# A change to a kernel

A Trainium2 kernel in Tile for eight cores. Each change is traced through the code before it is run; then its result is given, and at the end why.

## The inputs

From the reference program:

~~~python
kernel_name = 'mk_audio_tower_d1_tok_audfeat2048_r4_5bfe39'
~~~

The reference program's inputs, by name, type and shape, before any split over the cores:

~~~text
x: bfloat16 [64, 750, 1]
L0_tok_W: bfloat16 [512, 128]
L0_tok_b: bfloat16 [512]
L0_attn_Wq: bfloat16 [512, 512]
L0_attn_Wk: bfloat16 [512, 128]
L0_attn_Wv: bfloat16 [512, 128]
L0_attn_Wo: bfloat16 [512, 512]
L0_ffn_gate_w: bfloat16 [8, 512]
L0_ffn_gate_bias: bfloat16 [8]
L0_ffn_shared_gw: bfloat16 [1408, 512]
L0_ffn_shared_dw: bfloat16 [512, 704]
L0_ffn_up_w: bfloat16 [8, 704, 512]
L0_ffn_down_w: bfloat16 [8, 512, 352]
~~~

## The kernel

This version passes the check below.

~~~python
import numpy as np
import concourse.bass as bass
import concourse.tile as tile
from concourse import mybir
F32 = mybir.dt.float32
BF = mybir.dt.bfloat16
ACT = mybir.ActivationFunctionType
ALU = mybir.AluOpType
AX = mybir.AxisListType
CORES = ("core_a", "core_b", "hbm")
T = 80
NB = 8
NP = 10
C = 512
EPS = 1e-5
GROUPS = [list(range(8))]
HSC = 88
CH = [(0, 48), (48, 32)]
WARM = (28, 4, 4, 2, 6, 4, 5, 3, 12, 9)
SCALE = float(1.0 / np.sqrt(32.0))
def input_shard_spec():
    return {
        "x": (CORES, None, None),
        "L0_ffn_up_w": (CORES, None, None),
        "L0_ffn_down_w": (CORES, None, None),
    }
def _np_bf(a):
    import ml_dtypes
    return np.ascontiguousarray(a, dtype=np.float32).astype(ml_dtypes.bfloat16)
def _consts():
    ident = np.eye(128, dtype=np.float32)
    ones = np.ones((128, 128), np.float32)
    rot = np.zeros((128, 128), np.float32)
    for r in range(128):
        rot[r ^ 16, r] = 1.0
    negid = -np.eye(128, T, dtype=np.float32)
    b = np.arange(T) // NP
    mask = np.zeros((128, T), np.float32)
    mask[:T] = np.where(b[:, None] == b[None, :], 0.0, -1e30)
    rep = np.zeros((128, 4, 128), np.float32)
    for n in range(4):
        for g in range(4):
            for d in range(32):
                rep[32 * n + d, n, 32 * g + d] = 1.0
    cb = np.concatenate([ident, ones, rot], axis=1)
    ind = (np.arange(NB)[:, None] == b[None, :]).astype(np.float32)
    oi = np.ones((128, T), np.float32)
    oi[T:T + NB] = ind
    cb2 = np.concatenate([negid, mask, rep.reshape(128, 512), oi], axis=1)
    bm = np.tile(-1e30 * (1.0 - ind), (1, 16))
    freqs = 1.0 / 10000.0 ** (np.arange(0, 32, 2, dtype=np.float32) / 32)
    emb = np.outer(np.arange(NP, dtype=np.float32), freqs)
    cos = np.concatenate([np.cos(emb), np.cos(emb)], -1)
    sin = np.concatenate([-np.sin(emb), np.sin(emb)], -1)
    cosT = np.tile(np.tile(cos, (NB, 1)).T, (4, 1))
    sinT = np.tile(np.tile(sin, (NB, 1)).T, (4, 1))
    cf = np.concatenate([cosT, sinT], axis=1).astype(np.float32)
    sel = np.zeros((8, 8, 128), np.float32)
    for e in range(8):
        sel[e, e, :] = 1.0
    return cb, cb2, cf, sel, bm
def kernel(tc, ins, outs):
    nc = tc.nc
    with tc.sbuf_pool(name="sb", bufs=1) as sb, tc.psum_pool(name="ps", bufs=1) as ps:
        with tc.manual_schedule(
            engines={mybir.EngineType.PE, mybir.EngineType.Activation, mybir.EngineType.DVE}
        ):
            _body(tc, nc, sb, ps, ins, outs[0])
def _body(tc, nc, sb, ps, ins, out):
    x = ins["x"]
    tokW, tokb = ins["L0_tok_W"], ins["L0_tok_b"]
    Wq, Wk, Wv, Wo = (ins["L0_attn_W" + s] for s in "qkvo")
    gw, gb = ins["L0_ffn_gate_w"], ins["L0_ffn_gate_bias"]
    sgw, sdw = ins["L0_ffn_shared_gw"], ins["L0_ffn_shared_dw"]
    upw, dnw = ins["L0_ffn_up_w"], ins["L0_ffn_down_w"]
    cb_np, cb2_np, cf_np, sel_np, bm_np = _consts()
    cb_d = nc.inline_tensor(_np_bf(cb_np), name="const_bf")
    cb2_d = nc.inline_tensor(_np_bf(cb2_np), name="const_bf2")
    cf_d = nc.inline_tensor(cf_np, name="const_f32")
    bm_d = nc.inline_tensor(_np_bf(bm_np), name="const_bm")
    sel_d = nc.inline_tensor(_np_bf(sel_np), name="const_sel")
    mm = nc.tensor.matmul
    def B(i, shape, dt, name):
        return ps.tile(shape, dt, tag="B%d" % i, name=name)
    wz = sb.tile([128, 512], BF, name="wz")
    nc.vector.memset(wz[:], 0.0)
    wT = sb.tile([128, 1, C], BF, name="wT")
    nc.sync.dma_start_transpose(wT[:], tokW[:, :])
    wT = wT[:, 0, :]
    cb = sb.tile([128, 384], BF, name="cb")
    bt = sb.tile([1, C], BF, name="bt")
    nc.scalar.dma_start(out=bt[:], in_=tokb[:].rearrange("(o f) -> o f", o=1))
    nc.scalar.dma_start(out=cb[:, 0:128], in_=cb_d[:, 0:128])
    nc.scalar.dma_start(out=cb[:, 128:384], in_=cb_d[:, 128:384])
    ident, ones, rot = cb[:, 0:128], cb[:, 128:256], cb[:, 256:384]
    nc.scalar.preload_act_table_set("natural_log_exp_and_others")
    xt = sb.tile([T, 128], BF, name="xt")
    xf = x[:, :, :].flatten()
    xap = bass.AP(tensor=xf.tensor, offset=xf.offset, ap=[[750, NB], [64, NP], [1, 128]])
    nc.gpsimd.dma_start(out=xt[:], in_=xap)
    wk = sb.tile([128, 4, 128], BF, name="wk")
    nc.sync.dma_start(out=wk[:], in_=Wk[:, :].rearrange("(p k) f -> p k f", k=4))
    wq = sb.tile([128, 4, C], BF, name="wq")
    nc.sync.dma_start(out=wq[:], in_=Wq[:, :].rearrange("(p k) f -> p k f", k=4))
    cf = sb.tile([128, 160], F32, name="cf")
    nc.sync.dma_start(out=cf[:], in_=cf_d[:, :])
    cosT, sinT = cf[:, 0:T], cf[:, T:2 * T]
    cb2 = sb.tile([128, 752], BF, name="cb2")
    nc.sync.dma_start(out=cb2[:], in_=cb2_d[:, :])
    negid, mask, oi = cb2[:, 0:80], cb2[:, 80:160], cb2[:T + NB, 672:752]
    bd = sb.tile([T + NB, 4, 4, T], BF, name="bd")
    nc.sync.dma_start(out=bd[T:T + NB, :, :, :].rearrange("p g n t -> p (g n t)"), in_=bm_d[:, :])
    wv = sb.tile([128, 4, 128], BF, name="wv")
    nc.sync.dma_start(out=wv[:], in_=Wv[:, :].rearrange("(p k) f -> p k f", k=4))
    wo = sb.tile([128, 4, C], BF, name="wo")
    for n in range(4):
        nc.sync.dma_start(
            out=wo[32 * n:32 * n + 32, :, :],
            in_=Wo[128 * n:128 * n + 128, :].rearrange("(g d) c -> d g c", g=4),
        )
    gwn = sb.tile([8, C], BF, name="gwn")
    nc.gpsimd.dma_start(out=gwn[:], in_=gw[:, :])
    gbb = sb.tile([T, 8], BF, name="gbb")
    nc.gpsimd.dma_start(out=gbb[:], in_=gb[:].partition_broadcast(T))
    upT = sb.tile([128, 4, 704], BF, name="upT")
    nc.sync.dma_start_transpose(upT[:], upw[0, :, :])
    dT = sb.tile([128, 3, C], BF, name="dT")
    nc.sync.dma_start_transpose(dT[:, 0:2, :], dnw[0, :, 0:256])
    nc.sync.dma_start_transpose(dT[:, 2:3, :], dnw[0, :, 224:352])
    sgT = sb.tile([128, 4, 1408], BF, name="sgT")
    nc.sync.dma_start_transpose(sgT[:], sgw[:, :])
    pid = nc.sync.partition_id()
    sdn = sb.tile([128, 4, HSC], BF, name="sdn")
    nc.sync.dma_start(out=sdn[:], in_=sdw[:, :].rearrange("(m p) h -> p m h", m=4)[:, :, bass.ds(pid * HSC, HSC)])
    sel = sb.tile([8, 128], BF, name="sel")
    nc.sync.dma_start(out=sel[:], in_=sel_d[bass.ds(pid, 1), :, :].rearrange("o p f -> (o p) f"))
    nc.gpsimd.memset(dT[0:32, 2, :], 0.0)
    epst = sb.tile([128, 1], F32, name="epst")
    nc.gpsimd.memset(epst[:], EPS)
    io = sb.tile([T, 8], F32, name="io")
    nc.gpsimd.iota(io[:], pattern=[[1, 8]], base=0, channel_multiplier=0, allow_small_or_imprecise_dtypes=True)
    def heat(t, n, w=128):
        for _ in range(n):
            mm(t[:, 0:w], lhsT=wz[:, 0:128], rhs=wz[:, 0:w], start=True, stop=True)
    warm = B(0, [128, 512], F32, "warm")
    heat(warm, WARM[0])
    tp = B(1, [128, T], BF, "tp")
    nc.tensor.transpose(tp[:], xt[:], ident[:T, :T])
    junk = sb.tile([128, C], BF, name="junk")
    junk2 = sb.tile([1, C], BF, name="junk2")
    nmb = sb.tile([1, 1], F32, name="nmb")
    bc = sb.tile([1, C], BF, name="bc")
    nc.scalar.activation(junk2[:], bt[:], ACT.Identity, scale=-1.0 / C, accum_out=nmb[:])
    def centre(dst, src, nm):
        m_ = sb.tile([128, 1], F32, name="nm" + nm)
        nc.vector.tensor_scalar(junk[:], src, -1.0 / C, 0.0, op0=ALU.mult, op1=ALU.add, accum_out=m_[:])
        nc.vector.tensor_scalar(dst, src, m_[:], None, op0=ALU.add)
    wTc = sb.tile([128, C], BF, name="wTc")
    centre(wTc[:], wT, "w")
    xT = sb.tile([128, T], BF, name="xT")
    nc.vector.tensor_copy(xT[:], tp[:])
    nc.vector.tensor_scalar(bc[:], bt[:], nmb[:], None, op0=ALU.add)
    def embed(dst, w, bias, ms, last, step=False):
        def cols(t, m):
            return t.rearrange("p (q f) -> p f q", f=4)[:, m, :] if step else t[:, 128 * m:128 * m + 128]
        for i, m in enumerate(ms):
            mm(dst[:, i, :], lhsT=cols(bias, m), rhs=ones[0:1, :T], start=(i == 0), stop=False)
        for i, m in enumerate(ms):
            mm(dst[:, i, :], lhsT=cols(w, m), rhs=xT[:], start=False, stop=(last and i == len(ms) - 1))
    heat(warm, WARM[1])
    gwp = B(7, [128, 4, 8], BF, "gwp")
    for k in range(4):
        nc.tensor.transpose(gwp[:, k, :], gwn[:, 128 * k:128 * k + 128], ident[:8, :8])
    hp = [B(2 + i, [128, 2, T], F32, "hp%d" % i) for i in range(2)]
    for i in range(2):
        embed(hp[i], wTc[:], bc[:], (2 * i, 2 * i + 1), True, True)
    gwT = sb.tile([128, 4, 8], BF, name="gwT")
    nc.vector.tensor_copy(gwT[:], gwp[:])
    hc = sb.tile([128, 4, T], BF, name="hc")
    nc.vector.tensor_copy(hc[:, 0:2, :], hp[0][:])
    nc.scalar.copy(hc[:, 2:4, :], hp[1][:])
    heat(warm, WARM[2])
    kp = B(5, [128, T], F32, "kp")
    for k in range(4):
        mm(kp[:], lhsT=wk[:, k, :], rhs=hc[:, k, :], start=(k == 0), stop=(k == 3))
    sq = sb.tile([128, 4, T], BF, name="sq")
    nc.scalar.activation(sq[:, 0:2, :], hc[:, 0:2, :], ACT.Square)
    nc.vector.tensor_tensor(sq[:, 2:4, :], hc[:, 2:4, :], hc[:, 2:4, :], op=ALU.mult)
    kb = sb.tile([128, T], BF, name="kb")
    nc.vector.tensor_copy(kb[:], kp[:])
    ss = B(7, [128, T], F32, "ss")
    for k in range(4):
        mm(ss[:], lhsT=ones, rhs=sq[:, k, :], start=(k == 0), stop=(k == 3))
    kr = B(6, [128, T], F32, "kr")
    mm(kr[:], lhsT=rot, rhs=kb[:], start=True, stop=True)
    rb = sb.tile([128, T], F32, name="rb")
    nc.scalar.activation(rb[:], ss[:], ACT.Ln, scale=1.0 / C, bias=epst[:])
    nc.scalar.activation(rb[:], rb[:], ACT.Exp, scale=-0.5)
    qp = B(4, [128, 4, T], F32, "qp")
    heat(warm, WARM[3])
    for n in range(4):
        for k in range(4):
            mm(qp[:, n, :], lhsT=wq[:, k, 128 * n:128 * n + 128], rhs=hc[:, k, :],
               start=(n == 0 and k == 0), stop=(n == 3 and k == 3))
    qb = sb.tile([128, 4, T], BF, name="qb")
    nc.scalar.copy(qb[:], qp[:])
    cs_ = sb.tile([128, 2, T], BF, name="cs_")
    nc.vector.tensor_tensor(cs_[:, 0, :], cosT, rb[:], op=ALU.mult)
    nc.vector.tensor_tensor(cs_[:, 1, :], sinT, rb[:], op=ALU.mult)
    kt = sb.tile([128, 3, T], BF, name="kt")
    nc.vector.tensor_tensor(kt[:, 0, :], kb[:], cs_[:, 0, :], op=ALU.mult)
    nc.vector.tensor_tensor(kt[:, 1, :], kr[:], cs_[:, 1, :], op=ALU.mult)
    nc.vector.tensor_tensor(kt[:, 2, :], kt[:, 0, :], kt[:, 1, :], op=ALU.add)
    heat(warm, WARM[4])
    qr = B(5, [128, 4, T], F32, "qr")
    mm(qr[:], lhsT=rot, rhs=qb[:], start=True, stop=True)
    krp = B(6, [128, 4, T], F32, "krp")
    for n in range(4):
        mm(krp[:, n, :], lhsT=cb2[:, 160 + 128 * n:288 + 128 * n], rhs=kt[:, 2, :], start=(n == 0), stop=(n == 3))
    sc1 = B(7, [T, 1], F32, "sc1")
    for k in range(4):
        mm(sc1[:], lhsT=sq[:, k, :], rhs=ones[:, 0:1], start=(k == 0), stop=(k == 3))
    heat(warm, WARM[5])
    maskb = mask[:T].unsqueeze(1).to_broadcast([T, 4, T])
    S = [B(i, [T, 4, T], F32, "S%d" % i) for i in range(4)]
    for g in range(4):
        mm(S[g][:], lhsT=ident[:T, :T], rhs=maskb, start=True, stop=False)
    kT = sb.tile([128, 4, T], BF, name="kT")
    nc.scalar.copy(kT[:], krp[:])
    q1 = sb.tile([128, 4, T], BF, name="q1")
    q2 = sb.tile([128, 4, T], BF, name="q2")
    qT = sb.tile([128, 4, T], BF, name="qT")
    nc.vector.tensor_tensor(q1[:], qb[:], cs_[:, 0:1, :].to_broadcast([128, 4, T]), op=ALU.mult)
    nc.vector.tensor_tensor(q2[:], qr[:], cs_[:, 1:2, :].to_broadcast([128, 4, T]), op=ALU.mult)
    nc.vector.tensor_tensor(qT[:], q1[:], q2[:], op=ALU.add)
    rc = sb.tile([T, 1], F32, name="rc")
    nc.scalar.activation(rc[:], sc1[:], ACT.Ln, scale=1.0 / C, bias=epst[:T])
    nc.scalar.activation(rc[:], rc[:], ACT.Exp, scale=-0.5)
    for n in range(4):
        for g in range(4):
            r = slice(32 * g, 32 * g + 32)
            mm(S[g][:, n, :], lhsT=qT[r, n, :], rhs=kT[r, n, :], start=False, stop=(n == 3))
    vp = B(7, [T, 128], F32, "vp")
    for k in range(4):
        mm(vp[:], lhsT=hc[:, k, :], rhs=wv[:, k, :], start=(k == 0), stop=(k == 3))
    v = sb.tile([T, 128], BF, name="v")
    nc.scalar.activation(v[:], vp[:], ACT.Copy, scale=rc[:])
    ST = [B((4, 5, 6, 7)[g], [T, 4, T], F32, "ST%d" % g) for g in range(4)]
    for n in range(4):
        for g in range(4):
            r = slice(32 * g, 32 * g + 32)
            mm(ST[g][:, n, :], lhsT=kT[r, n, :], rhs=qT[r, n, :], start=(n == 0), stop=False)
    negb = negid[:T].unsqueeze(1).to_broadcast([T, 4, T])
    mx = [sb.tile([T, 4], BF, name="mx%d" % g) for g in range(4)]
    def row_max(g):
        nc.vector.reduce_max(mx[g][:], S[g][:], axis=AX.X)
    def diag(g, eng):
        eng.tensor_tensor(bd[:T, g, :, :], negb, mx[g][:].unsqueeze(2).to_broadcast([T, 4, T]), op=ALU.mult)
    row_max(0)
    diag(0, nc.gpsimd)
    row_max(1)
    row_max(2)
    diag(1, nc.vector)
    diag(2, nc.gpsimd)
    row_max(3)
    diag(3, nc.vector)
    woc = sb.tile([128, 4, C], BF, name="woc")
    for g in range(4):
        centre(woc[:, g, :], wo[:, g, :], "o%d" % g)
    z_ps = B(0, [128, 4, T], F32, "z_ps")
    y_ps = B(1, [128, 4, T], F32, "y_ps")
    h2 = [B(2 + i, [128, 2, T], F32, "h2%d" % i) for i in range(2)]
    pT = sb.tile([T, 4, 4, T], BF, name="pT")
    rz = sb.tile([128, 4, T], F32, name="rz")
    yT = sb.tile([128, 4, T], BF, name="yT")
    def probs(g):
        mm(ST[g][:], lhsT=oi, rhs=bd[:, g, :, :], start=False, stop=True)
        nc.scalar.activation(pT[:, g, :, :], ST[g][:], ACT.Exp, scale=SCALE)
    def values(gs):
        for n in range(4):
            rows = slice(32 * n, 32 * n + 32)
            mm(z_ps[rows, gs, :], lhsT=ones[:T, 0:32], rhs=pT[:, gs, n, :], start=True, stop=True)
        for n in range(4):
            rows = slice(32 * n, 32 * n + 32)
            mm(y_ps[rows, gs, :], lhsT=v[:, rows], rhs=pT[:, gs, n, :], start=True, stop=True)
    def normalise(gs):
        nc.scalar.activation(rz[:, gs, :], z_ps[:, gs, :], ACT.Ln)
        nc.scalar.activation(rz[:, gs, :], rz[:, gs, :], ACT.Exp, scale=-1.0)
    def heat3(t, n):
        for _ in range(n):
            mm(t[:], lhsT=wz[:, 0:128], rhs=wz[:, 0:t.shape[1] * t.shape[2]].rearrange("p (a b) -> p a b", a=t.shape[1]), start=True, stop=True)
    lo, hi = slice(0, 2), slice(2, 4)
    heat3(z_ps, WARM[6])
    probs(0)
    for i in range(2):
        embed(h2[i], wTc[:], bc[:], (2 * i, 2 * i + 1), False)
    probs(1)
    heat3(z_ps, WARM[7])
    probs(2)
    values(lo)
    probs(3)
    normalise(lo)
    sp = B(4, [128, 4, T], F32, "sp")
    embed(sp, wT, bt[:], range(4), False)
    values(hi)
    normalise(hi)
    ss2 = B(5, [128, T], F32, "ss2")
    heat(ss2, WARM[8], T)
    nc.vector.tensor_tensor(yT[:, lo, :], y_ps[:, lo, :], rz[:, lo, :], op=ALU.mult)
    nc.vector.tensor_tensor(yT[:, hi, :], y_ps[:, hi, :], rz[:, hi, :], op=ALU.mult)
    sq2 = sb.tile([128, 4, T], BF, name="sq2")
    for m in range(4):
        for g in range(4):
            mm(h2[m // 2][:, m % 2, :], lhsT=woc[:, g, 128 * m:128 * m + 128], rhs=yT[:, g, :],
               start=False, stop=(g == 3 and m % 2 == 1))
        if m % 2:
            nc.scalar.activation(sq2[:, m - 1:m + 1, :], h2[m // 2][:], ACT.Square)
    for m in range(2):
        for g in range(4):
            mm(sp[:, m, :], lhsT=wo[:, g, 128 * m:128 * m + 128], rhs=yT[:, g, :], start=False, stop=False)
    for k in range(4):
        mm(ss2[:], lhsT=ones, rhs=sq2[:, k, :], start=(k == 0), stop=(k == 3))
    rb2 = sb.tile([128, T], F32, name="rb2")
    nc.scalar.activation(rb2[:], ss2[:], ACT.Ln, scale=1.0 / C, bias=epst[:])
    nc.scalar.activation(rb2[:], rb2[:], ACT.Exp, scale=-0.5)
    for m in range(2, 4):
        for g in range(4):
            mm(sp[:, m, :], lhsT=wo[:, g, 128 * m:128 * m + 128], rhs=yT[:, g, :], start=False, stop=(g == 3 and m == 3))
    hot = B(7, [128, 512], F32, "hot")
    heat(hot, WARM[9])
    xg, ot, rcv, fsb, ev = [], [], [], [], []
    mine = sb.tile([128, T // 16, 4, 16], BF, name="mine")
    for c, (c0, tn) in enumerate(CH):
        xg.append(sb.tile([128, 8, 4 * tn], BF, name="xg%d" % c))
        ot.append(sb.tile([128, 8, 4, tn], BF, name="ot%d" % c))
        rcv.append(sb.tile([128, 8, 4 * tn], BF, name="rcv%d" % c))
        fsb.append(sb.tile([tn, C], BF, name="fsb%d" % c))
        ev.append(sb.tile([tn, 8, C], BF, name="ev%d" % c))
    wm = sb.tile([8, T], BF, name="wm")
    shr = sb.tile([HSC, 8, T], BF, name="shr")
    wg = sb.tile([8, 8, T], BF, name="wg")
    nch = len(CH)
    idf = sb.tile([8, 8], F32, name="idf")
    nc.vector.tensor_copy(idf[:], ident[:8, :8])
    base = sb.tile([128, 4, T], F32, name="base")
    with tc.collective(
        replica_groups=GROUPS,
        shared_outs=[t[:] for t in xg + rcv + ev + [wg, shr]],
        sems=3 * nch + 2,
    ) as cc:
        for c, (c0, tn) in enumerate(CH):
            us = slice(c0 // 16, (c0 + tn) // 16)
            for i in range(2):
                nc.vector.tensor_tensor(
                    mine[:, us, 2 * i:2 * i + 2, :].rearrange("p u k t -> p k u t"),
                    h2[i][:, :, c0:c0 + tn].rearrange("p k (u t) -> p k u t", t=16),
                    rb2[:, c0:c0 + tn].rearrange("p (u t) -> p u t", t=16).unsqueeze(1).to_broadcast([128, 2, tn // 16, 16]),
                    op=ALU.mult,
                )
            inc = cc.remote_dma_broadcast_einops(
                xg[c][:], mine[:, us, :, :].rearrange("p u k t -> p (u k t)"), remote_sem=cc.sems[c],
                repeat="R p f -> S p R f",
            )
            cc.wait_inc(cc.sems[c], inc, acquire=[xg[c][:]])
        lp = B(5, [8, T], F32, "lp")
        for k in range(4):
            mm(lp[:], lhsT=gwT[:, k, :], rhs=mine[:, :, k, :], start=(k == 0), stop=(k == 3))
        lT = sb.tile([8, T], F32, name="lT")
        nc.scalar.activation(lT[:], lp[:], ACT.Exp, scale=-1.0)
        nc.scalar.preload_act_table_set("silu_and_others")
        lq = B(5, [T, 8], F32, "lq")
        nc.tensor.transpose(lq[:], lT[:], idf[:])
        shh = sb.tile([HSC, 8, T], BF, name="shh")
        sgs = sb.tile([HSC, 8, T], BF, name="sgs")
        for q, (bg, bu) in enumerate(((6, 2), (7, 3))):
            pg, pu = B(bg, [HSC, 4, T], F32, "pg"), B(bu, [HSC, 4, T], F32, "pu")
            for dst, o0 in ((pg, 704), (pu, 0)):
                for i in range(4):
                    o = o0 + HSC * (4 * q + i)
                    for k in range(4):
                        mm(dst[:, i, :], lhsT=sgT[:, k, o:o + HSC], rhs=mine[:, :, k, :], start=(k == 0), stop=(k == 3))
            h = slice(4 * q, 4 * q + 4)
            nc.scalar.activation(sgs[:, h, :], pg[:], ACT.Silu)
            if q == 0:
                sc = sb.tile([T, 8], F32, name="sc")
                nc.vector.tensor_scalar_add(sc[:], lq[:], 1.0)
                nc.vector.reciprocal(sc[:], sc[:])
                sl = sb.tile([T, 8], F32, name="sl")
                nc.vector.tensor_tensor(sl[:], sc[:], gbb[:], op=ALU.add)
                m8 = sb.tile([T, 8], F32, name="m8")
                i8 = sb.tile([T, 8], mybir.dt.uint32, name="i8")
                nc.vector.max(m8[:], sl[:])
                nc.vector.max_index(i8[:], m8[:], sl[:])
            nc.vector.tensor_tensor(shh[:, h, :], pu[:], sgs[:, h, :], op=ALU.mult)
        fi = sb.tile([T, 2], F32, name="fi")
        nc.vector.tensor_copy(fi[:], i8[:, 0:2])
        w1 = sb.tile([T, 8], F32, name="w1")
        w2 = sb.tile([T, 8], F32, name="w2")
        sm = sb.tile([T, 1], F32, name="sm")
        nc.vector.scalar_tensor_tensor(w1[:], io[:], fi[:, 0:1], sc[:], op0=ALU.is_equal, op1=ALU.mult)
        nc.vector.scalar_tensor_tensor(w2[:], io[:], fi[:, 1:2], sc[:], op0=ALU.is_equal, op1=ALU.mult)
        nc.vector.scalar_tensor_tensor(w1[:], w1[:], 1.0, w2[:], op0=ALU.mult, op1=ALU.add, accum_out=sm[:])
        nc.vector.reciprocal(sm[:], sm[:])
        wb = sb.tile([T, 8], BF, name="wb")
        nc.vector.tensor_scalar_mul(wb[:], w1[:], sm[:])
        sinc = cc.remote_dma_broadcast_einops(
            shr[:], shh[:], remote_sem=cc.sems[3 * nch + 1], rearrange="R p S f -> S p R f"
        )
        cc.wait_inc(cc.sems[3 * nch + 1], sinc, acquire=[shr[:]])
        sdp = B(6, [HSC, C], BF, "sdp")
        dl = sb.tile([HSC, C], BF, name="dl")
        for m in range(4):
            nc.tensor.transpose(sdp[:, 128 * m:128 * m + 128], sdn[:, m, :], ident)
        nc.scalar.copy(dl[:], sdp[:])
        hs = {}
        def send_weights():
            wtp = B(5, [8, T], BF, "wtp")
            nc.tensor.transpose(wtp[:], wb[:], ident[:T, :T])
            nc.vector.tensor_copy(wm[:], wtp[:])
            winc = cc.remote_dma_broadcast_einops(wg[:], wm[:], remote_sem=cc.sems[3 * nch], repeat="R p f -> S p R f")
            cc.wait_inc(cc.sems[3 * nch], winc, acquire=[wg[:]])
        nb = [0]
        TILES = [0, 128, 224]
        def ffn_up(c, j):
            c0, tn = CH[c]
            o = TILES[j]
            xr = xg[c][:].rearrange("p r (u k t) -> p (r u) k t", k=4, t=16)
            b = nb[0] % 2
            nb[0] += 1
            gp = B((0, 2)[b], [128, 8 * tn], F32, "gp")
            g3 = gp[:].rearrange("p (q t) -> p q t", t=16)
            sg = sb.tile([128, 8 * tn], BF, name="sg%d_%d" % (c, j))
            hh = sb.tile([128, 8 * tn], BF, name="hh%d_%d" % (c, j))
            hs.setdefault(c, {})[j] = hh
            up = B((1, 3)[b], [128, 8 * tn], F32, "up")
            u3 = up[:].rearrange("p (q t) -> p q t", t=16)
            for k in range(4):
                mm(g3, lhsT=upT[:, k, o:o + 128], rhs=xr[:, :, k, :], start=(k == 0), stop=(k == 3))
            for k in range(4):
                mm(u3, lhsT=upT[:, k, 352 + o:480 + o], rhs=xr[:, :, k, :], start=(k == 0), stop=(k == 3))
            nc.scalar.activation(sg[:], gp[:], ACT.Silu)
            if c in wbc:
                weigh(sg, c, j)
            else:
                late.setdefault(c, []).append(j)
            nc.vector.tensor_tensor(hh[:], up[:], sg[:], op=ALU.mult)
        def weigh(h, c, j):
            nc.vector.tensor_tensor(h[:], h[:], wbc[c][:].rearrange("p r t -> p (r t)"), op=ALU.mult)
        def scale(c):
            for j in late.pop(c, []):
                weigh(hs[c][j], c, j)
        wbc, late = {}, {}
        def route(c):
            c0, tn = CH[c]
            wps = B(5, [128, 8, tn], F32, "wps")
            mm(wps[:], lhsT=sel[:], rhs=wg[:, :, c0:c0 + tn], start=True, stop=True)
            wbc[c] = sb.tile([128, 8, tn], BF, name="wbc%d" % c)
            nc.scalar.copy(wbc[c][:], wps[:])
        nd = [0]
        def ffn_down(c, m, banks=(6, 7)):
            c0, tn = CH[c]
            dp = B(banks[nd[0] % len(banks)], [128, 8, tn], F32, "dp")
            nd[0] += 1
            dpf = dp[:].rearrange("p r t -> p (r t)")
            cs = slice(128 * m, 128 * m + 128)
            mm(dp[:], lhsT=dl[:, cs], rhs=shr[:, :, c0:c0 + tn], start=True, stop=False)
            for j in range(3):
                mm(dpf, lhsT=dT[:, j, cs], rhs=hs[c][j][:], start=False, stop=(j == 2))
            if m % 2:
                nc.vector.tensor_copy(ot[c][:, :, m, :], dp[:])
            else:
                nc.scalar.copy(ot[c][:, :, m, :], dp[:])
        def send(c):
            inc = cc.remote_dma_broadcast_einops(
                rcv[c][:], ot[c][:].rearrange("p r k t -> p r (k t)"), remote_sem=cc.sems[nch + c],
                rearrange="R p S f -> S p R f",
            )
            cc.wait_inc(cc.sems[nch + c], inc, acquire=[rcv[c][:]])
        def finish(c):
            c0, tn = CH[c]
            es = B(4, [128, 4 * tn], F32, "es")
            for r in range(8):
                mm(es[:], lhsT=ident, rhs=rcv[c][:, r, :], start=(r == 0), stop=(r == 7))
            ssb = sb.tile([128, 4, tn], BF, name="ssb%d" % c)
            nc.vector.tensor_tensor(ssb[:], es[:].rearrange("p (k t) -> p k t", k=4), base[:, :, c0:c0 + tn], op=ALU.add)
            fp = [B(b, [tn, 256], BF, "fp") for b in (5, 4)]
            for m in range(4):
                nc.tensor.transpose(fp[m // 2][:, 128 * (m % 2):128 * (m % 2) + 128], ssb[:, m, :], ident)
            nc.scalar.copy(fsb[c][:, 0:256], fp[0][:])
            nc.vector.tensor_copy(fsb[c][:, 256:512], fp[1][:])
            inc = cc.remote_dma_broadcast_einops(
                ev[c][:], fsb[c][:], remote_sem=cc.sems[2 * nch + c], repeat="R p f -> S p R f"
            )
            cc.wait_inc(cc.sems[2 * nch + c], inc, acquire=[ev[c][:]])
            nc.sync.dma_start(
                out=out[:, :, :].rearrange("(r b) n f -> (b n) r f", r=8)[c0:c0 + tn], in_=ev[c][:]
            )
        def rest():
            nc.scalar.copy(base[:], sp[:])
        ffn_up(0, 0)
        ffn_up(0, 1)
        send_weights()
        ffn_up(0, 2)
        rest()
        route(0)
        ffn_up(1, 0)
        route(1)
        scale(0)
        ffn_up(1, 1)
        scale(1)
        ffn_down(0, 0)
        ffn_up(1, 2)
        ffn_down(0, 1)
        ffn_down(0, 2)
        ffn_down(0, 3)
        send(0)
        ffn_down(1, 0, (6, 7, 0, 1))
        ffn_down(1, 1, (6, 7, 0, 1))
        ffn_down(1, 2, (6, 7, 0, 1))
        ffn_down(1, 3, (6, 7, 0, 1))
        send(1)
        finish(0)
        finish(1)
~~~

## The check

Each version is built for the chip and then run in the instruction-level simulator with its race detector on. The run must end, and the outputs must be finite and agree with the reference within bounds. A version can fail by a data race, a semaphore race, a deadlock, NaN or inf, wrong values, a read of memory that it has not written, or a refusal by the build. The simulator fills memory that was never written with NaN and refuses most reads of bytes that still belong to an earlier tile. Tile gives a tile its slot at its first write; tiles of one tag take their slots in the order in which the code first writes them, while other ready work may be reordered; a deadlock over slots is found when the kernel is built.

## Change 1, to the kernel above

~~~diff
--- before.py
+++ after.py
@@ -14,9 +14,10 @@
 C = 512
 EPS = 1e-5
 GROUPS = [list(range(8))]
-HSC = 88
+HSW = 124
+HSO = 116
 CH = [(0, 48), (48, 32)]
-WARM = (28, 4, 4, 2, 6, 4, 5, 3, 12, 9)
+WARM = (25, 4, 4, 2, 2, 2, 0, 0, 10, 9)
 SCALE = float(1.0 / np.sqrt(32.0))
 def input_shard_spec():
     return {
@@ -87,13 +88,12 @@
     wT = sb.tile([128, 1, C], BF, name="wT")
     nc.sync.dma_start_transpose(wT[:], tokW[:, :])
     wT = wT[:, 0, :]
-    cb = sb.tile([128, 384], BF, name="cb")
     bt = sb.tile([1, C], BF, name="bt")
     nc.scalar.dma_start(out=bt[:], in_=tokb[:].rearrange("(o f) -> o f", o=1))
-    nc.scalar.dma_start(out=cb[:, 0:128], in_=cb_d[:, 0:128])
-    nc.scalar.dma_start(out=cb[:, 128:384], in_=cb_d[:, 128:384])
+    nc.scalar.preload_act_table_set("natural_log_exp_and_others")
+    cb = sb.tile([128, 384], BF, name="cb")
+    nc.sync.dma_start(out=cb[:], in_=cb_d[:, :])
     ident, ones, rot = cb[:, 0:128], cb[:, 128:256], cb[:, 256:384]
-    nc.scalar.preload_act_table_set("natural_log_exp_and_others")
     xt = sb.tile([T, 128], BF, name="xt")
     xf = x[:, :, :].flatten()
     xap = bass.AP(tensor=xf.tensor, offset=xf.offset, ap=[[750, NB], [64, NP], [1, 128]])
@@ -109,12 +109,11 @@
     nc.sync.dma_start(out=cb2[:], in_=cb2_d[:, :])
     negid, mask, oi = cb2[:, 0:80], cb2[:, 80:160], cb2[:T + NB, 672:752]
     bd = sb.tile([T + NB, 4, 4, T], BF, name="bd")
-    nc.sync.dma_start(out=bd[T:T + NB, :, :, :].rearrange("p g n t -> p (g n t)"), in_=bm_d[:, :])
     wv = sb.tile([128, 4, 128], BF, name="wv")
     nc.sync.dma_start(out=wv[:], in_=Wv[:, :].rearrange("(p k) f -> p k f", k=4))
     wo = sb.tile([128, 4, C], BF, name="wo")
     for n in range(4):
-        nc.sync.dma_start(
+        (nc.sync if n < 2 else nc.gpsimd).dma_start(
             out=wo[32 * n:32 * n + 32, :, :],
             in_=Wo[128 * n:128 * n + 128, :].rearrange("(g d) c -> d g c", g=4),
         )
@@ -122,19 +121,24 @@
     nc.gpsimd.dma_start(out=gwn[:], in_=gw[:, :])
     gbb = sb.tile([T, 8], BF, name="gbb")
     nc.gpsimd.dma_start(out=gbb[:], in_=gb[:].partition_broadcast(T))
+    nc.gpsimd.dma_start(out=bd[T:T + NB, :, :, :].rearrange("p g n t -> p (g n t)"), in_=bm_d[:, :])
+    sgT = sb.tile([128, 4, 1408], BF, name="sgT")
+    nc.sync.dma_start_transpose(sgT[:], sgw[:, :])
     upT = sb.tile([128, 4, 704], BF, name="upT")
     nc.sync.dma_start_transpose(upT[:], upw[0, :, :])
-    dT = sb.tile([128, 3, C], BF, name="dT")
-    nc.sync.dma_start_transpose(dT[:, 0:2, :], dnw[0, :, 0:256])
-    nc.sync.dma_start_transpose(dT[:, 2:3, :], dnw[0, :, 224:352])
-    sgT = sb.tile([128, 4, 1408], BF, name="sgT")
-    nc.sync.dma_start_transpose(sgT[:], sgw[:, :])
+    dT = sb.tile([128, 2, C], BF, name="dT")
+    nc.sync.dma_start_transpose(dT[:], dnw[0, :, 0:256])
+    dn3 = sb.tile([128, 4, 96], BF, name="dn3")
+    nc.sync.dma_start(out=dn3[:], in_=dnw[0, :, 256:352].rearrange("(m p) h -> p m h", m=4))
     pid = nc.sync.partition_id()
-    sdn = sb.tile([128, 4, HSC], BF, name="sdn")
-    nc.sync.dma_start(out=sdn[:], in_=sdw[:, :].rearrange("(m p) h -> p m h", m=4)[:, :, bass.ds(pid * HSC, HSC)])
+    sdn = sb.tile([128, 4, HSW], BF, name="sdn")
+    nc.sync.dma_start(
+        out=sdn[:], in_=sdw[:, :].rearrange("(m p) h -> p m h", m=4)[:, :, bass.ds((pid % 6) * HSO, HSW)]
+    )
     sel = sb.tile([8, 128], BF, name="sel")
     nc.sync.dma_start(out=sel[:], in_=sel_d[bass.ds(pid, 1), :, :].rearrange("o p f -> (o p) f"))
-    nc.gpsimd.memset(dT[0:32, 2, :], 0.0)
+    shh = sb.tile([HSW, 8, T], BF, name="shh")
+    nc.gpsimd.memset(shh[:], 0.0)
     epst = sb.tile([128, 1], F32, name="epst")
     nc.gpsimd.memset(epst[:], EPS)
     io = sb.tile([T, 8], F32, name="io")
@@ -211,7 +215,13 @@
     nc.vector.tensor_tensor(kt[:, 0, :], kb[:], cs_[:, 0, :], op=ALU.mult)
     nc.vector.tensor_tensor(kt[:, 1, :], kr[:], cs_[:, 1, :], op=ALU.mult)
     nc.vector.tensor_tensor(kt[:, 2, :], kt[:, 0, :], kt[:, 1, :], op=ALU.add)
-    heat(warm, WARM[4])
+    maskb = mask[:T].unsqueeze(1).to_broadcast([T, 4, T])
+    S = {}
+    def score_mask(g):
+        S[g] = B(g, [T, 4, T], F32, "S%d" % g)
+        mm(S[g][:], lhsT=ident[:T, :T], rhs=maskb, start=True, stop=False)
+    score_mask(1)
+    score_mask(2)
     qr = B(5, [128, 4, T], F32, "qr")
     mm(qr[:], lhsT=rot, rhs=qb[:], start=True, stop=True)
     krp = B(6, [128, 4, T], F32, "krp")
@@ -220,11 +230,8 @@
     sc1 = B(7, [T, 1], F32, "sc1")
     for k in range(4):
         mm(sc1[:], lhsT=sq[:, k, :], rhs=ones[:, 0:1], start=(k == 0), stop=(k == 3))
-    heat(warm, WARM[5])
-    maskb = mask[:T].unsqueeze(1).to_broadcast([T, 4, T])
-    S = [B(i, [T, 4, T], F32, "S%d" % i) for i in range(4)]
-    for g in range(4):
-        mm(S[g][:], lhsT=ident[:T, :T], rhs=maskb, start=True, stop=False)
+    score_mask(3)
+    score_mask(0)
     kT = sb.tile([128, 4, T], BF, name="kT")
     nc.scalar.copy(kT[:], krp[:])
     q1 = sb.tile([128, 4, T], BF, name="q1")
@@ -256,6 +263,12 @@
         nc.vector.reduce_max(mx[g][:], S[g][:], axis=AX.X)
     def diag(g, eng):
         eng.tensor_tensor(bd[:T, g, :, :], negb, mx[g][:].unsqueeze(2).to_broadcast([T, 4, T]), op=ALU.mult)
+    woc = sb.tile([128, 4, C], BF, name="woc")
+    wom = sb.tile([128, 4], F32, name="wom")
+    junk3 = sb.tile([128, C], BF, name="junk3")
+    for g in range(1, 4):
+        nc.scalar.activation(junk3[:], wo[:, g, :], ACT.Identity, scale=-1.0 / C, accum_out=wom[:, g:g + 1])
+    centre(woc[:, 0, :], wo[:, 0, :], "o0")
     row_max(0)
     diag(0, nc.gpsimd)
     row_max(1)
@@ -264,9 +277,8 @@
     diag(2, nc.gpsimd)
     row_max(3)
     diag(3, nc.vector)
-    woc = sb.tile([128, 4, C], BF, name="woc")
-    for g in range(4):
-        centre(woc[:, g, :], wo[:, g, :], "o%d" % g)
+    for g in range(1, 4):
+        nc.vector.tensor_scalar(woc[:, g, :], wo[:, g, :], wom[:, g:g + 1], None, op0=ALU.add)
     z_ps = B(0, [128, 4, T], F32, "z_ps")
     y_ps = B(1, [128, 4, T], F32, "y_ps")
     h2 = [B(2 + i, [128, 2, T], F32, "h2%d" % i) for i in range(2)]
@@ -290,15 +302,15 @@
         for _ in range(n):
             mm(t[:], lhsT=wz[:, 0:128], rhs=wz[:, 0:t.shape[1] * t.shape[2]].rearrange("p (a b) -> p a b", a=t.shape[1]), start=True, stop=True)
     lo, hi = slice(0, 2), slice(2, 4)
-    heat3(z_ps, WARM[6])
+    heat3(z_ps, WARM[4])
     probs(0)
-    for i in range(2):
-        embed(h2[i], wTc[:], bc[:], (2 * i, 2 * i + 1), False)
     probs(1)
-    heat3(z_ps, WARM[7])
+    embed(h2[0], wTc[:], bc[:], (0, 1), False)
     probs(2)
     values(lo)
+    heat3(h2[1], WARM[5])
     probs(3)
+    embed(h2[1], wTc[:], bc[:], (2, 3), False)
     normalise(lo)
     sp = B(4, [128, 4, T], F32, "sp")
     embed(sp, wT, bt[:], range(4), False)
@@ -309,10 +321,13 @@
     nc.vector.tensor_tensor(yT[:, lo, :], y_ps[:, lo, :], rz[:, lo, :], op=ALU.mult)
     nc.vector.tensor_tensor(yT[:, hi, :], y_ps[:, hi, :], rz[:, hi, :], op=ALU.mult)
     sq2 = sb.tile([128, 4, T], BF, name="sq2")
+    def out_proj(dst, i, w, m, gs, stop):
+        for g in gs:
+            mm(dst[:, i, :], lhsT=w[:, g, 128 * m:128 * m + 128], rhs=yT[:, g, :], start=False, stop=(stop and g == gs[-1]))
     for m in range(4):
-        for g in range(4):
-            mm(h2[m // 2][:, m % 2, :], lhsT=woc[:, g, 128 * m:128 * m + 128], rhs=yT[:, g, :],
-               start=False, stop=(g == 3 and m % 2 == 1))
+        out_proj(h2[m // 2], m % 2, woc, m, (0, 1), False)
+    for m in range(4):
+        out_proj(h2[m // 2], m % 2, woc, m, (2, 3), m % 2 == 1)
         if m % 2:
             nc.scalar.activation(sq2[:, m - 1:m + 1, :], h2[m // 2][:], ACT.Square)
     for m in range(2):
@@ -337,7 +352,7 @@
         fsb.append(sb.tile([tn, C], BF, name="fsb%d" % c))
         ev.append(sb.tile([tn, 8, C], BF, name="ev%d" % c))
     wm = sb.tile([8, T], BF, name="wm")
-    shr = sb.tile([HSC, 8, T], BF, name="shr")
+    shr = sb.tile([HSW, 8, T], BF, name="shr")
     wg = sb.tile([8, 8, T], BF, name="wg")
     nch = len(CH)
     idf = sb.tile([8, 8], F32, name="idf")
@@ -368,30 +383,26 @@
         lT = sb.tile([8, T], F32, name="lT")
         nc.scalar.activation(lT[:], lp[:], ACT.Exp, scale=-1.0)
         nc.scalar.preload_act_table_set("silu_and_others")
-        lq = B(5, [T, 8], F32, "lq")
-        nc.tensor.transpose(lq[:], lT[:], idf[:])
-        shh = sb.tile([HSC, 8, T], BF, name="shh")
-        sgs = sb.tile([HSC, 8, T], BF, name="sgs")
-        for q, (bg, bu) in enumerate(((6, 2), (7, 3))):
-            pg, pu = B(bg, [HSC, 4, T], F32, "pg"), B(bu, [HSC, 4, T], F32, "pu")
-            for dst, o0 in ((pg, 704), (pu, 0)):
-                for i in range(4):
-                    o = o0 + HSC * (4 * q + i)
-                    for k in range(4):
-                        mm(dst[:, i, :], lhsT=sgT[:, k, o:o + HSC], rhs=mine[:, :, k, :], start=(k == 0), stop=(k == 3))
-            h = slice(4 * q, 4 * q + 4)
-            nc.scalar.activation(sgs[:, h, :], pg[:], ACT.Silu)
-            if q == 0:
-                sc = sb.tile([T, 8], F32, name="sc")
-                nc.vector.tensor_scalar_add(sc[:], lq[:], 1.0)
-                nc.vector.reciprocal(sc[:], sc[:])
-                sl = sb.tile([T, 8], F32, name="sl")
-                nc.vector.tensor_tensor(sl[:], sc[:], gbb[:], op=ALU.add)
-                m8 = sb.tile([T, 8], F32, name="m8")
-                i8 = sb.tile([T, 8], mybir.dt.uint32, name="i8")
-                nc.vector.max(m8[:], sl[:])
-                nc.vector.max_index(i8[:], m8[:], sl[:])
-            nc.vector.tensor_tensor(shh[:, h, :], pu[:], sgs[:, h, :], op=ALU.mult)
+        sgs = sb.tile([HSW, 6, T], BF, name="sgs")
+        pg, pu = B(6, [HSW, 6, T], F32, "pg"), B(2, [HSW, 6, T], F32, "pu")
+        for dst, o0 in ((pg, 704), (pu, 0)):
+            for i in range(6):
+                o = o0 + HSO * i
+                for k in range(4):
+                    mm(dst[:, i, :], lhsT=sgT[:, k, o:o + HSW], rhs=mine[:, :, k, :], start=(k == 0), stop=(k == 3))
+                if dst is pg and i == 0:
+                    lq = B(5, [T, 8], F32, "lq")
+                    nc.tensor.transpose(lq[:], lT[:], idf[:])
+        nc.scalar.activation(sgs[:], pg[:], ACT.Silu)
+        sc = sb.tile([T, 8], F32, name="sc")
+        nc.vector.tensor_scalar_add(sc[:], lq[:], 1.0)
+        nc.vector.reciprocal(sc[:], sc[:])
+        sl = sb.tile([T, 8], F32, name="sl")
+        nc.vector.tensor_tensor(sl[:], sc[:], gbb[:], op=ALU.add)
+        m8 = sb.tile([T, 8], F32, name="m8")
+        i8 = sb.tile([T, 8], mybir.dt.uint32, name="i8")
+        nc.vector.max(m8[:], sl[:])
+        nc.vector.max_index(i8[:], m8[:], sl[:])
         fi = sb.tile([T, 2], F32, name="fi")
         nc.vector.tensor_copy(fi[:], i8[:, 0:2])
         w1 = sb.tile([T, 8], F32, name="w1")
@@ -403,15 +414,20 @@
         nc.vector.reciprocal(sm[:], sm[:])
         wb = sb.tile([T, 8], BF, name="wb")
         nc.vector.tensor_scalar_mul(wb[:], w1[:], sm[:])
+        nc.vector.tensor_tensor(shh[0:HSO, 0:5, :], pu[0:HSO, 0:5, :], sgs[0:HSO, 0:5, :], op=ALU.mult)
+        nc.vector.tensor_tensor(shh[:, 5, :], pu[:, 5, :], sgs[:, 5, :], op=ALU.mult)
         sinc = cc.remote_dma_broadcast_einops(
             shr[:], shh[:], remote_sem=cc.sems[3 * nch + 1], rearrange="R p S f -> S p R f"
         )
         cc.wait_inc(cc.sems[3 * nch + 1], sinc, acquire=[shr[:]])
-        sdp = B(6, [HSC, C], BF, "sdp")
-        dl = sb.tile([HSC, C], BF, name="dl")
+        sdp = B(7, [HSW, C], BF, "sdp")
+        dl = sb.tile([HSW, C], BF, name="dl")
+        d3p = B(5, [96, C], BF, "d3p")
+        d3 = sb.tile([96, C], BF, name="d3")
         for m in range(4):
             nc.tensor.transpose(sdp[:, 128 * m:128 * m + 128], sdn[:, m, :], ident)
-        nc.scalar.copy(dl[:], sdp[:])
+        for m in range(4):
+            nc.tensor.transpose(d3p[:, 128 * m:128 * m + 128], dn3[:, m, :], ident)
         hs = {}
         def send_weights():
             wtp = B(5, [8, T], BF, "wtp")
@@ -420,24 +436,24 @@
             winc = cc.remote_dma_broadcast_einops(wg[:], wm[:], remote_sem=cc.sems[3 * nch], repeat="R p f -> S p R f")
             cc.wait_inc(cc.sems[3 * nch], winc, acquire=[wg[:]])
         nb = [0]
-        TILES = [0, 128, 224]
+        TILES = [(0, 128), (128, 128), (256, 96)]
         def ffn_up(c, j):
             c0, tn = CH[c]
-            o = TILES[j]
+            o, w = TILES[j]
             xr = xg[c][:].rearrange("p r (u k t) -> p (r u) k t", k=4, t=16)
             b = nb[0] % 2
             nb[0] += 1
-            gp = B((0, 2)[b], [128, 8 * tn], F32, "gp")
+            gp = B((0, 2)[b], [w, 8 * tn], F32, "gp")
             g3 = gp[:].rearrange("p (q t) -> p q t", t=16)
-            sg = sb.tile([128, 8 * tn], BF, name="sg%d_%d" % (c, j))
-            hh = sb.tile([128, 8 * tn], BF, name="hh%d_%d" % (c, j))
+            sg = sb.tile([w, 8 * tn], BF, name="sg%d_%d" % (c, j))
+            hh = sb.tile([w, 8 * tn], BF, name="hh%d_%d" % (c, j))
             hs.setdefault(c, {})[j] = hh
-            up = B((1, 3)[b], [128, 8 * tn], F32, "up")
+            up = B((1, 3)[b], [w, 8 * tn], F32, "up")
             u3 = up[:].rearrange("p (q t) -> p q t", t=16)
             for k in range(4):
-                mm(g3, lhsT=upT[:, k, o:o + 128], rhs=xr[:, :, k, :], start=(k == 0), stop=(k == 3))
+                mm(g3, lhsT=upT[:, k, o:o + w], rhs=xr[:, :, k, :], start=(k == 0), stop=(k == 3))
             for k in range(4):
-                mm(u3, lhsT=upT[:, k, 352 + o:480 + o], rhs=xr[:, :, k, :], start=(k == 0), stop=(k == 3))
+                mm(u3, lhsT=upT[:, k, 352 + o:352 + o + w], rhs=xr[:, :, k, :], start=(k == 0), stop=(k == 3))
             nc.scalar.activation(sg[:], gp[:], ACT.Silu)
             if c in wbc:
                 weigh(sg, c, j)
@@ -445,7 +461,8 @@
                 late.setdefault(c, []).append(j)
             nc.vector.tensor_tensor(hh[:], up[:], sg[:], op=ALU.mult)
         def weigh(h, c, j):
-            nc.vector.tensor_tensor(h[:], h[:], wbc[c][:].rearrange("p r t -> p (r t)"), op=ALU.mult)
+            r = slice(0, TILES[j][1])
+            nc.vector.tensor_tensor(h[:], h[:], wbc[c][r].rearrange("p r t -> p (r t)"), op=ALU.mult)
         def scale(c):
             for j in late.pop(c, []):
                 weigh(hs[c][j], c, j)
@@ -465,7 +482,7 @@
             cs = slice(128 * m, 128 * m + 128)
             mm(dp[:], lhsT=dl[:, cs], rhs=shr[:, :, c0:c0 + tn], start=True, stop=False)
             for j in range(3):
-                mm(dpf, lhsT=dT[:, j, cs], rhs=hs[c][j][:], start=False, stop=(j == 2))
+                mm(dpf, lhsT=(d3[:, cs] if j == 2 else dT[:, j, cs]), rhs=hs[c][j][:], start=False, stop=(j == 2))
             if m % 2:
                 nc.vector.tensor_copy(ot[c][:, :, m, :], dp[:])
             else:
@@ -496,17 +513,19 @@
                 out=out[:, :, :].rearrange("(r b) n f -> (b n) r f", r=8)[c0:c0 + tn], in_=ev[c][:]
             )
         def rest():
+            nc.scalar.copy(dl[:], sdp[:])
+            nc.vector.tensor_copy(d3[:], d3p[:])
             nc.scalar.copy(base[:], sp[:])
         ffn_up(0, 0)
+        rest()
         ffn_up(0, 1)
         send_weights()
         ffn_up(0, 2)
-        rest()
+        ffn_up(1, 0)
+        ffn_up(1, 1)
         route(0)
-        ffn_up(1, 0)
         route(1)
         scale(0)
-        ffn_up(1, 1)
         scale(1)
         ffn_down(0, 0)
         ffn_up(1, 2)
~~~

### Trace

1. The hunks, in order.
- Constants: `HSC = 88` becomes `HSW = 124`, `HSO = 116`; `WARM` has new counts.
- `cb` is loaded by one sync DMA; `bt` stays on the scalar queue.
- The `bm_d` load into `bd[T:T+NB]` and half of `wo` move to the gpsimd queue.
- `dT` shrinks to two tiles; `dn3` [128,4,96] is added; `sgT` is loaded earlier; `sdn` is 124 wide at `(pid % 6) * HSO`; the memset of `dT` goes; `shh` is allocated early and zeroed.
- Score masks are issued as 1, 2, then 3, 0 (banks 1, 2, 3, 0); two heats go.
- The `woc` means use ACT accumulators `wom[:, 1:4]` and `junk3`.
- `h2[1]` (bank 3) gets a heat and a later embed; `out_proj` splits g into (0,1) and (2,3).
- Shared FFN: six slices in banks 6 and 2, `lq` transposed mid-loop; `sdp` moves to bank 7, `d3p` takes bank 5.
- `TILES` carries widths; the final copies move into `rest()`, and the tail order changes.

2. Do six slices cover 704 hidden units exactly once? `o = o0 + HSO * i`: i=0 reads 0..123, i=2 reads 232..355, i=5 reads 580..703. For gates, i=5 ends at 704+704 = 1408, the width of `sgT`. Slices 0..4 keep `shh[0:HSO, 0:5, :]`, units 116i..116i+115, up to 579; slice 5 keeps all 124, 580..703. Each unit is counted once.

3. What multiplies the unused rows? `nc.gpsimd.memset(shh[:], 0.0)` covers [124,8,80]; the two DVE products then write slices 0..4 rows 0..115 and slice 5. Slices 6 and 7 and rows 116..123 of 0..4 stay zero. Destination cores 6 and 7 load `sdn` at offsets 0 and 116, finite data, and multiply zeros. Core 3 loads 348..471; its last eight rows meet zeros. All 124 rows of `shr` arrive from the broadcast, so nothing unwritten is read. Tile orders the memset before the DVE writes through tile history.

4. Is `bass.ds((pid % 6) * HSO, HSW)` legal? The largest true offset is 580, and 580+124 = 704, inside `sdw`. If the builder bounded `pid % 6` by 7, it would see 936 and could refuse. The printed lines do not show how the remainder is lowered or bounded, and the Trainium skill does not say. The arithmetic itself is in range; a small build risk remains.

5. Sizes of the new PSUM tiles: `pg` and `pu` use 6*80*4 = 1920 B, under 2048. `sdp` [124,512] BF and `d3p` [96,512] BF use 1024 B. The largest FFN tile is 8*48*4 = 1536 B. Each matmul output slice stays in one bank, which meets the one-bank rule of the Trainium skill's PSUM page. Closed.

6. Repeated `start=(k == 0)` for i in one bank: could a later start destroy slice 0? The same page states that the first matmul flag clears bits, not data, and slice i-1 has finished its four k before slice i starts. The `lq` transpose between i=0 and i=1 goes to bank 5, so it does not touch the group.

7. Bank 5 order from `ss2` on: `ss2`, `lp`, `lq`, `d3p`, `wtp`, `wps`, `wps`, `fp`, `fp`. `lq` waits for the ACT Exp that reads `lp`; `lT` is produced by that Exp, and ACT needs nothing from `pg` before it. `d3p` waits for `tensor_scalar_add(sc[:], lq[:], 1.0)` on DVE, which precedes the rest of the routing. `wtp` waits for the `d3` copy. Does that copy sit behind anything needing `wtp`? It is in `rest()`, called after `ffn_up(0, 0)` and before `send_weights()`. DVE reaches it after the `hh0_0` product, which needs only `xg[0]` and banks 0 and 1. No cycle.

8. Bank 7: `hot`, then `sdp`, then the second `dp`. `sdp` is released by the ACT copy to `dl` in `rest()`, before any `ffn_down`. Bank 6: `pg` is released by the Silu before the first `dp`. Bank 2: `pu` is read by the two `shh` products, which precede DVE's FFN work; `ffn_up(0, 1)` takes bank 2 afterwards. Banks 4, 0, 1 and 3 keep their old succession, and `base` still reads `sp` before `es`.

9. Early masks: `score_mask(1)` follows `tp`, read by the `xT` copy; mask 2 follows `hp[0]` and mask 3 `hp[1]`, both read into `hc`; mask 0 follows the last `heat(warm, WARM[3])`. All those reads stand earlier than the consumers PE is waiting on. All four masks precede the score matmuls with `start=False`, and nothing else writes banks 0..3 between. `S` is filled as a dictionary before `row_max` reads it.

10. Do `woc` values keep their meaning? For g=1..3 ACT accumulates -1/512 times `wo`, leaving minus the mean in `wom[:, g:g+1]`; DVE adds it. Column 0 of `wom` is never read. g=0 uses `centre`. All four `woc` slots are written before `out_proj`. The ACT instructions need only `wo`; PE progress is not required beyond `v`, which already precedes them.

11. `heat3(h2[1], WARM[5])`: two closed matmuls write zeros over bank 3, waiting on `row_max(3)`. Can that block? `row_max(3)` waits on scores and stands behind the DVE diagonal `diag(1, nc.vector)`, which depends on `mx[1]`; no later PE result. Afterwards `embed(h2[1], ...)` starts with `start=(i == 0)`, clearing the bits, so m=3's first write overwrites. `probs(3)` in between uses bank 7.

12. `out_proj`: for every m, g runs 0,1 then 2,3, each once, with `start=False`. The stop falls at m=1,g=3 for `h2[0]` and m=3,g=3 for `h2[1]`. Square on bank 2 runs while PE writes bank 3: different banks, so no collision.

13. FFN widths: tile 2 is o=256, w=96: gates 256..351, up 608..703. `dn3[:, m, :]` holds rows 128m+p, units 256..351; its transpose gives `d3[h, 128m+p]`, matching `dT[p, j, c]`. The matmul contracts 96 rows of `d3` with 96 of `hh`. The old zeroed overlap at 224 is no longer needed, so removing its memset is consistent. `wbc[c][r]` is sliced to 96 rows in `weigh`.

14. Tail: `late[0]` = [0,1,2] and `late[1]` = [0,1]; `scale(0)` and `scale(1)` weigh each once, and `ffn_up(1, 2)` weighs `sg` because `wbc[1]` exists. Every tile is weighted exactly once before its down projection. The collective waits keep their pairs: the `sinc` and `winc` lines still send and acquire the same semaphores.

15. Loads: the `bd` mask rows now come from a gpsimd DMA, tracked on the tile before `probs(0)` reads all 88 rows. `cb` is whole before `ident` is used. All plain transposes stay on the sync queue, so there is still one transposing stream. SBUF growth is a few KiB (`junk3`, `dn3`, `d3`), offset by `dT` and `sgs`.

16. No fault follows from the printed lines. The riskiest new access is the padded `shr` against `dl` on cores 6 and 7, closed by `nc.gpsimd.memset(shh[:], 0.0)`; the bank 5 chain is closed by `rest()` standing before `send_weights()`. What remains is the unseen treatment of `pid % 6`. The forecast is a pass.

Verdict before the run: it passes the check (chance of passing: 86 in 100).

### Result

The version passed the check.

## Why change 1 passed

A near version deadlocked:

~~~text
concourse.bass_interp.DeadlockException: Deadlock detected!
Tile up_629 (needed by I-634, InstMatmult from kernel.py::452) is waiting for a slot of tag 'B3' of pool 'ps' (bufs=1); all of that tag's slots are held by d3p_602.
If the tiles on a line above must be live at the same time, raise bufs= for their tag or give some of them another tag.
Core 0, ins I-635, InstMatmult from kernel.py::452 deadlocked waiting for instruction I-634, InstMatmult from kernel.py::452 to start in instruction I-635
Core 0, ins I-636, InstMatmult from kernel.py::452 deadlocked waiting for instruction I-635, InstMatmult from kernel.py::452 to start in instruction I-636
[cut]
~~~

From that version to this one:

~~~diff
--- before.py
+++ after.py
@@ -113,5 +113,9 @@
     nc.sync.dma_start(out=wv[:], in_=Wv[:, :].rearrange("(p k) f -> p k f", k=4))
     wo = sb.tile([128, 4, C], BF, name="wo")
-    nc.sync.dma_start(out=wo[:], in_=Wo[:, :].rearrange("(n g d) c -> n d g c", n=4, g=4))
+    for n in range(4):
+        (nc.sync if n < 2 else nc.gpsimd).dma_start(
+            out=wo[32 * n:32 * n + 32, :, :],
+            in_=Wo[128 * n:128 * n + 128, :].rearrange("(g d) c -> d g c", g=4),
+        )
     gwn = sb.tile([8, C], BF, name="gwn")
     nc.gpsimd.dma_start(out=gwn[:], in_=gw[:, :])
@@ -419,5 +423,5 @@
         sdp = B(7, [HSW, C], BF, "sdp")
         dl = sb.tile([HSW, C], BF, name="dl")
-        d3p = B(3, [96, C], BF, "d3p")
+        d3p = B(5, [96, C], BF, "d3p")
         d3 = sb.tile([96, C], BF, name="d3")
         for m in range(4):
@@ -514,6 +518,6 @@
             nc.scalar.copy(base[:], sp[:])
         ffn_up(0, 0)
+        rest()
         ffn_up(0, 1)
-        rest()
         send_weights()
         ffn_up(0, 2)
~~~

The riskiest point is where `d3p` lives and when it is freed. It sits in bank 5, taken next by `wtp` in `send_weights()`. Its reader, `nc.vector.tensor_copy(d3[:], d3p[:])`, is in `rest()`, which now runs before `ffn_up(0, 1)` and so before `send_weights()`. After the routing and the `shh` products DVE has only the `hh` product of `ffn_up(0, 0)` in front of the copy, fed from banks 0 and 1, so the copy waits on no PE result after the matmuls of that call.

The near version had `d3p = B(3, ...)` and `rest()` after `ffn_up(0, 1)`. That call takes banks 2 and 3, so its `up` needed the slot the message says is held by `d3p_602`. The slot is freed by the `d3` copy, which stood on DVE behind the `hh` product that reads that same `up`: the cycle. The rule, from the message and the code: with one slot per tag, on an engine whose order `manual_schedule` fixes (as here), the old tile's last read must come, in its engine's order, before any instruction that needs the new tile. From the code, either the bank or the call order alone would break this cycle (not run). The `wo` hunk does not touch it.

On a chip. No chip run of this version is shown, and a pass in the simulator leaves that open.

The trace in hindsight. The forecast was right. Step 7 decided it: it asked whether the `d3` copy could stand behind something that needs `wtp`, and closed that with `rest()` before `send_weights()`. Step 8 is false where it says "Banks 4, 0, 1 and 3 keep their old succession": bank 3 formerly held the second `pu` between `h2[1]` and the first `up` of that bank, by the pair `(7, 3)`; now `up` follows `h2[1]` directly. That line passed over the bank in which the near version deadlocked. The pass settles the build doubt of step 4 over `pid % 6`, which rested on unseen builder behaviour.

To carry over. When a change gives a new PSUM tile a tag with one slot and postpones the copy that empties it, find the next tile of that tag and check that the copy stands, on its own engine, before every instruction that needs that next tile.
